# A change to a kernel

A Trainium2 kernel in raw Bass. Each change is traced through the code before it is run; then its result is given, and at the end why.

## The inputs

From the reference program:

~~~python
kernel_name = 'mk_gnn_resnorm_d2_gnn_r32_5ffcd7'
_drawn_inputs = setup_inputs
def setup_inputs(seed: int=0):
    np.random.seed(seed)
    _w = jnp.asarray
    def _rec_inputs():
        import jax
        import jax.numpy as jnp
        _gk = jax.random.key(seed)
        x = -0.000202 + 1 * jax.random.normal(jax.random.fold_in(_gk, 1), (3125, 128), jnp.float32)
        _s = jax.random.randint(jax.random.fold_in(_gk, 2), (50000,), 0, 3125, jnp.int32)
        _d = jax.random.randint(jax.random.fold_in(_gk, 3), (50000,), 0, 3125, jnp.int32)
        _loop = jnp.arange(3125, dtype=jnp.int32)
        src = jnp.concatenate([_s, _d, _loop])
        dst = jnp.concatenate([_d, _s, _loop])
        _o = jnp.argsort(dst, stable=True)
        src = src[_o]
        dst = dst[_o]
        return (x, src, dst)
    x, src, dst = _rec_inputs()
    def _L0_gnn_setup():
        import jax, jax.numpy as jnp
        import numpy as np
        K = 3
        ALPHA = 0.5
        key = jax.random.key(seed)
        k1, k2, k3, k4 = jax.random.split(key, 4)
        N, E, D_IN, D_OUT = (50000, 20000, 128, 128)
        h = jax.random.normal(k1, (N, D_IN), dtype=jnp.float32)
        W = jax.random.normal(k2, (D_OUT, D_IN), dtype=jnp.float32) * (1.0 / np.sqrt(D_IN))
        src = jax.random.randint(k3, (E,), 0, N, dtype=jnp.int64)
        dst = jax.random.randint(k4, (E,), 0, N, dtype=jnp.int64)
        return {'h': h, 'W': W, 'src': src, 'dst': dst}
    _L0_gnn_all = _L0_gnn_setup()
    _L0_gnn_in = {k: v for k, v in _L0_gnn_all.items() if k in ('W',)}
    del _L0_gnn_all
    def _L1_gnn_setup():
        import jax, jax.numpy as jnp
        import numpy as np
        N_NODES = 50000
        N_EDGES = 25000
        H = 128
        LN_EPS = 1e-05
        key = jax.random.key(seed)
        ks = jax.random.split(key, 8)
        x = jax.random.normal(ks[0], (N_NODES, H), dtype=jnp.float32)
        edge_index = jax.random.randint(ks[1], (2, N_EDGES), 0, N_NODES, dtype=jnp.int64)
        W1 = jax.random.normal(ks[2], (2 * H, H), dtype=jnp.float32) * 0.02
        b1 = jnp.zeros((H,), dtype=jnp.float32)
        W2 = jax.random.normal(ks[3], (H, 1), dtype=jnp.float32) * 0.02
        b2 = jnp.zeros((1,), dtype=jnp.float32)
        gamma = jnp.ones((H,), dtype=jnp.float32)
        beta = jnp.zeros((H,), dtype=jnp.float32)
        return {'x': x, 'edge_index': edge_index, 'W1': W1, 'b1': b1, 'W2': W2, 'b2': b2, 'gamma': gamma, 'beta': beta}
    _L1_gnn_all = _L1_gnn_setup()
    _L1_gnn_in = {k: v for k, v in _L1_gnn_all.items() if k in ('W1', 'b1', 'W2', 'b2', 'gamma', 'beta')}
    del _L1_gnn_all
    return {'x': x, 'src': src, 'dst': dst, 'L0_gnn_W': _L0_gnn_in['W'], 'L1_gnn_W1': _L1_gnn_in['W1'], 'L1_gnn_b1': _L1_gnn_in['b1'], 'L1_gnn_W2': _L1_gnn_in['W2'], 'L1_gnn_b2': _L1_gnn_in['b2'], 'L1_gnn_gamma': _L1_gnn_in['gamma'], 'L1_gnn_beta': _L1_gnn_in['beta']}
def setup_inputs(seed=0):
    import zlib
    import numpy as np
    out = dict(_drawn_inputs(seed))
    spreads = {'L1_gnn_b1': (0.0, 0.8), 'L1_gnn_gamma': (1.0, 0.2), 'L1_gnn_beta': (0.0, 0.1)}
    factors = {'L1_gnn_W1': 5.882, 'L1_gnn_W2': 5.657}
    for name, (base, spread) in spreads.items():
        noise = np.random.default_rng([zlib.crc32(name.encode()), seed]).standard_normal(out[name].shape)
        drawn = base * np.exp(spread * noise) if base else spread * noise
        out[name] = jnp.asarray(drawn.astype(out[name].dtype))
    for name, factor in factors.items():
        out[name] = (out[name] * factor).astype(out[name].dtype)
    return out
~~~

## The kernel

This version passes the check below. Parts that the changes do not touch are left out, as marked.

~~~python
import concourse.bass as bass
from concourse import mybir
from contextlib import ExitStack
def gnn_kernel(nc, x, src, dst, w0, w1, b1, w2, b2, gamma, beta, out):
    f32, i32 = mybir.dt.float32, mybir.dt.int32
    f16, f8 = mybir.dt.float16, mybir.dt.float8e4
    ALU, ACT = mybir.AluOpType, mybir.ActivationFunctionType
    ET = mybir.EngineType
    P = 128
    N, D = x.shape
    E = src.shape[0]
    NB = -(-N // P)
    NPAD = NB * P
    JW = 20
    CODES = NB * JW
    TPB = 4
    BPS = 4
# ... lines 18 to 20 left out
    T = SB * TPS
    NBAT = SB * BPS
# ... lines 23 to 25 left out
    QR = P // BPS
# ... lines 27 to 35 left out
    GT = 2 * TPB
    OFF_MAX = JW - TW
    KW = 4
    AWAY = 128.0
    MW = NB * TW
# ... lines 41 to 43 left out
    POOLED = 25
    BATCHES_POOLED = POOLED * BPS
    FIRST_BLOCK = 12
    DENSE = NB - FIRST_BLOCK
# ... lines 48 to 50 left out
    HD = P // 2
    BUCKETS = NB + 1
# ... lines 53 to 58 stand in the diff
    TOTAL = UNITS * DENSE
    STEPS = TOTAL + LEAD + 3
    assert BUCKETS % 2 == 0 and UNITS >= 13 and BATCHES_POOLED <= STEPS - 3 - RAMP and UNITS * 8 <= P
# ... lines 62 to 70 left out
        return sum(b is not None for b in batch_at[0:max(s + 1, 0)])
# ... lines 72 to 86 left out
        return next((hs for hs in range(HALF_BLOCKS) if sorted_at(hs) + lag == s), None)
# ... lines 88 to 95 left out
    with ctx:
        def sb(name, shape, dt):
            return ctx.enter_context(nc.sbuf_tensor(name, shape, dt))
        def sem(name):
            return ctx.enter_context(nc.semaphore(name))
        bank = [ctx.enter_context(nc.psum_tensor(f"bank{i}", [P, 512], f32)) for i in range(8)]
        src_table = nc.dram_tensor("src_table", (NPAD, 2 * D), f32, kind="Internal").ap()
# ... lines 103 to 109 stand in the diff
        hx = hx_words[:, 0:NB * D].rearrange("p (b k) -> p b k", k=D)
        ys_words = sb("ys", [P, max(NB * D, 2 * TB * P)], f32)
# ... lines 112 to 120 left out
        def carve(block, taken, sizes, dt=f32):
            words = 1
            for n in sizes:
                words *= n
            words = words // 2 if dt == f16 else words
            view = block[:, taken[0]:taken[0] + words]
            taken[0] += words
            view = view.bitcast(dt) if dt != f32 else view
            if len(sizes) == 1:
                return view
            if len(sizes) == 2:
                return view.rearrange("p (a b) -> p a b", b=sizes[1])
            return view.rearrange("p (a b c) -> p a b c", b=sizes[1], c=sizes[2])
        aggT = sb("aggT", [P, max(NPAD, TB * P)], f32)
        taken = [0]
# ... lines 136 to 139 left out
        qwin = [carve(region, taken, [2 * D], f16) for _ in range(2)]
        ohJ = [carve(region, taken, [TPS // 2, JW, 2], f16) for _ in range(2)]
        reused = taken[0]
        turned_hot = [carve(region, taken, [8 * P], f16) for _ in range(3)]
        slots_here = [carve(region, taken, [8 * P], f16) for _ in range(3)]
        hot = [carve(region, taken, [2, HD, 2], f16) for _ in range(2)]
        hot_weights = [carve(region, taken, [4, HD, 2], f16) for _ in range(3)]
        hot_end = taken[0]
        y_rows = [carve(region, taken, [2, 4 * D], f16) for _ in range(4)]
# ... lines 149 to 152 left out
        q_pair = [carve(region, taken, [2, D], f16) for _ in range(2)]
# ... lines 154 to 157 left out
        taken = [reused]
# ... lines 159 to 164 left out
        taken = [0]
# ... lines 166 to 182 left out
        scaled_high = carve(u1_words, [3 * T + NBAT], [NBAT])
        code = sb("code", [P, T], f16)
# ... lines 185 to 190 stand in the diff
        basebc = sb("basebc", [P, NBAT], f32)
        base = {k: sb(f"base{k}", [1, NBAT + 4], i32) for k in (0, 4)}
        rowid = sb("rowid", [P, SB], f32)
        step_f = sb("step_f", [P, NBAT], f32)
        one = sb("one", [P, 1], f32)
        iota = sb("iota", [P, 512], f16)
        twice = sb("twice", [P, MW, 2], f16)
        ident = sb("ident", [P, P], f32)
        ones = sb("ones", [1, P], f32)
        place = sb("place", [P, 1], f32)
# ... lines 201 to 210 left out
        stage = sb("stage", [P, GT * MW + 2 * GT * P + 2 * NB * KW], f32)
        one_hots = ((stage, 0), (stage, stage_words), (aggT, TB * P), (hx_words, 0), (hx_words, stage_words))
        M, L, K = [], [], []
        for block, first in one_hots:
# ... lines 215 to 220 left out
        taken = [0]
# ... lines 222 to 225 left out
        key_hot = [carve(stage, taken, [NB + 1, REACH], f16) for _ in range(2)]
        running = carve(stage, taken, [NB + 1, REACH], f16)
        G_last = carve(stage, sorted_end, [TPS - G_FIRST, 4 * D], f16)
# ... lines 229 to 237 stand in the diff
        dst_here = [carve(stage, taken, [REACH], f16) for _ in range(2)]
        place_here = carve(stage, taken, [REACH], f16)
        half_ids = carve(stage, taken, [HALF_BLOCKS])
# ... lines 241 to 245 left out
        taken = [0]
        loads = [carve(aggT, taken, [2, NB + 1, REACH], f16) for _ in range(2)]
        place_hot = carve(aggT, taken, [REACH // 2, P, 2], f16)
        turned_slots = [carve(aggT, taken, [P], f16) for _ in range(DENSE)]
        assert taken[0] <= NPAD
        KEYS_FROM = NB - -(-2 * T // D)
        taken = [KEYS_FROM * D]
# ... lines 253 to 256 left out
        taken = [0]
# ... lines 258 to 262 left out
        taken = [0]
# ... lines 264 to 304 left out
        verdict_sums = sb("verdict_sums", [P, 3], f32)
        flag_f = sb("flag_f", [1, 3], f32)
# ... lines 307 to 336 left out
        hop_psum = sem("hop_psum")
# ... lines 338 to 352 left out
        y_split = sem("y_split")
        pq_split = sem("pq_split")
        high_part = sem("high_part")
        p_tabled = [sem(f"p_tabled{i}") for i in range(2)]
        q_tabled = [sem(f"q_tabled{i}") for i in range(2)]
# ... lines 358 to 360 left out
        ohT_ready = sem("ohT_ready")
        s_psum = sem("s_psum")
# ... lines 363 to 378 left out
        sort_set = sem("sort_set")
# ... lines 380 to 382 left out
        q_loaded = [sem(f"q_loaded{i}") for i in range(2)]
# ... lines 384 to 390 left out
        slots_copied = sem("slots_copied")
        slots_stored = sem("slots_stored")
        slots_loaded = [sem(f"slots_loaded{i}") for i in range(3)]
# ... lines 394 to 396 left out
        turned_ready = sem("turned_ready")
        pair_psum = sem("pair_psum")
# ... lines 399 to 401 left out
        parts_copied = sem("parts_copied")
# ... lines 403 to 406 left out
        flag_ready = sem("flag_ready")
# ... lines 408 to 424 left out
        chain = {n: sem(f"chain_{n}") for n in (
            "prep", "hop0", "hop1", "hop2", "norm", "verdict", "last", "s_set", "s_edges", "s_nodes", "s_last",
            "keys", "rows", "sort")}
        block = ctx.enter_context(nc.Block())
        def chained(eng, name, before, length):
            done = [0]
            def link(ins=None):
                if ins is None:
                    assert done[0] == length, (name, done[0])
                    return
                done[0] += 1
                ins.then_inc(chain[name], 1)
                eng.wait_ge(chain[name], before + done[0])
            return link
        def load_four(engine, table, n, most):
            _, vals = nc.values_load_multi_w_load_instructions(
                table[0:1, bass.ds(n * BPS, BPS)], engines=[engine], min_val=0, max_val=most,
                skip_runtime_bounds_check_because="targets lie in 0..N-1, padding is N, places are clamped")
            return vals
# ... lines 444 to 448 left out
        def in_pairs(eng, body, first, end, peeled=1):
# ... lines 450 to 511 left out
        def _(sp):
            whole, full = E // (P * P), (E % (P * P)) // P
            at = whole * P * P
            sp.wait_ge(pads_set, 2)
            for a, ap in enumerate((src, dst)):
# ... lines 517 to 522 left out
                if E % P:
                    sp.dma_start(rows[full:full + 1, a, whole, 0:E % P],
                                 ap[at + full * P:E].rearrange("(p i) -> p i", p=1)).then_inc(idx_loaded, 16)
# ... lines 526 to 529 left out
            sp.dma_start(xs[0:N - whole * P, whole, :], x[whole * P:N, :]).then_inc(x_loaded, 16)
            sp.dma_start(w0s[:, :], w0).then_inc(w_loaded, 16)
            sp.dma_start(w1s[:, :, :], w1.rearrange("(a k) j -> k a j", a=2)).then_inc(w_loaded, 16)
            for i, a in enumerate((b1, w2.rearrange("k o -> (k o)"), gamma, beta)):
                sp.dma_start(vec[:, i, :], a.rearrange("(o k) -> o k", o=1).broadcast_to([P, D]))\
                  .then_inc(w_loaded, 16)
# ... lines 536 to 549 stand in the diff
                    sp.wait_ge(y_split, c + 1)
                    sp.dma_start(src_split[c * P:(c + 1) * P, 2 * D:4 * D], y_table[:, c, :]).then_inc(y_tabled[p], 16)
                if c < 2:
                    return
                sp.wait_ge(pq_split, c - 1)
                sp.dma_start(src_split[(c - 2) * P:(c - 1) * P, 0:2 * D], p_table[:, c - 2, :]).then_inc(p_tabled[p], 16)
                sp.dma_start(tgt_split[(c - 2) * P:(c - 1) * P, :].rearrange("p (a k) -> p a k", a=2),
                             q16[p][:, :, :]).then_inc(q_tabled[p], 16)
            for s in range(2 * NB):
                hs = sort_of(s, 6)
# ... lines 560 to 611 stand in the diff
            for g, (b0, b_end) in enumerate(LAST_GROUPS):
                sp.wait_ge(res_ready, g + 1)
                whole = min(b_end, N // P)
# ... lines 615 to 622 left out
            with where_needed(sp):
# ... lines 624 to 627 left out
                sp.dma_start(xs[0:N - whole * P, whole, :], x[whole * P:N, :]).then_inc(x_loaded, 16)
# ... lines 629 to 631 left out
                def general_tables(b):
                    sp.wait_ge(s_rows_ready, b + 1)
                    hold(sp, b)
                    here = bass.ds(b * P, P)
                    sp.dma_start(src_table[here, 0:D], Ps[0][:, :]).then_inc(s_rows_tabled, 16)
                    sp.dma_start(src_table[here, D:2 * D], t1[0][:, :]).then_inc(s_rows_tabled, 16)
                    sp.dma_start(tgt_table[here, :], Qs[0][:, :]).then_inc(s_rows_tabled, 16)
                over_blocks(sp, general_tables)
                def general_store(b):
# ... lines 641 to 643 left out
                    sp.dma_start(out[bass.ds(b * P, size), :], res[0][0:size, 0, :]).then_inc(s_stored, 16)
# ... lines 645 to 647 left out
        def _(g):
            nc.gpsimd.memset(rows[:, 0, E // (P * P):TB, :], NPAD + P).then_inc(pads_set, 1)
            nc.gpsimd.memset(rows[:, 1, E // (P * P):TB, :], N).then_inc(pads_set, 1)
            nc.gpsimd.memset(xs[:, NB - 1, :], 0.0).then_inc(pads_set, 1)
            nc.gpsimd.memset(ident[:, :], 0.0).then_inc(consts_set, 1)
            nc.gpsimd.iota(iota[:, :], pattern=[[1, 512]], base=0, channel_multiplier=0,
                           allow_small_or_imprecise_dtypes=True)
# ... lines 655 to 660 stand in the diff
                           allow_small_or_imprecise_dtypes=True)
            nc.gpsimd.iota(first_targets[:, :], pattern=[[0, 1]], base=FIRST_BLOCK * P, channel_multiplier=HD,
                           allow_small_or_imprecise_dtypes=True)
            g.wait_ge(consts_set, 1)
            nc.gpsimd.affine_select(out=ident[:, :], in_=ident[:, :], compare_op=ALU.not_equal, fill=1.0,
                                    base=0, pattern=[[-1, P]], channel_multiplier=1).then_inc(consts_set, 1)
# ... lines 667 to 669 left out
            nc.gpsimd.memset(count_bytes[:, :, N:NPAD], 0).then_inc(pads_cleared, 1)
# ... lines 671 to 678 left out
            link(nc.gpsimd.affine_select(out=fold[:, 0:P], in_=fold[:, 0:P], compare_op=ALU.is_gt, fill=0.0,
                                         base=0, pattern=[[1, P]], channel_multiplier=-1))
            link(nc.gpsimd.tensor_copy(earlier[:, :], fold[:, 0:P]))
            nc.gpsimd.tensor_copy(ident16[:, :], ident[:, :]).then_inc(ident16_set, 1)
            def sort_keys(hs):
# ... lines 684 to 686 left out
                at = g.value_load(starts[0:1, hs:hs + 1], min_val=0, max_val=T - REACH)
                here = bass.ds(at, REACH)
                if hs >= 2:
                    g.wait_ge(loads_ready, hs - 1)
                    g.wait_ge(chain["sort"], 4 * (hs - 2) + 1)
# ... lines 692 to 696 left out
            def sort_loads(hs):
                g.wait_ge(keyed, hs + 1)
                g.wait_ge(chain["sort"], 4 * hs + 1)
                if hs >= 2:
                    g.wait_ge(slots_psum, hs - 1)
                for i, load in enumerate((dst_here, src_here)):
                    z = nc.gpsimd.tensor_tensor(loads[hs % 2][:, i, :, :], key_hot[hs % 2][:, :, :],
# ... lines 704 to 710 stand in the diff
                    nc.gpsimd.memset(widest[:, NBAT - 1:NBAT], float(JW - 1))
                    link(nc.gpsimd.tensor_scalar(widest[:, 0:NBAT - 1], step_f[:, 1:NBAT], float(JW - 1), None, ALU.min))
# ... lines 713 to 740 left out
            def sort_ahead(first, end):
                for hs in range(first, end):
                    if hs >= 2:
                        sort_loads(hs - 2)
                    if hs < HALF_BLOCKS:
                        sort_keys(hs)
                    if 3 <= hs < 12:
# ... lines 748 to 763 stand in the diff
                if c < NB:
                    g.wait_ge(y_ready, c + 1)
# ... lines 766 to 768 left out
                    nc.gpsimd.tensor_tensor(y_table[:, c, D:2 * D], blk(ys, c), y_table[:, c, 0:D], ALU.subtract)\
                      .then_inc(y_split, 1)
# ... lines 771 to 775 left out
                if b >= 2:
                    g.wait_ge(q_tabled[p], 8 * (b - p))
# ... lines 778 to 782 left out
                nc.gpsimd.tensor_tensor(q16[p][:, 1, :], Qs[p][:, :], q16[p][:, 0, :], ALU.subtract)\
                  .then_inc(pq_split, 1)
            for c in range(NB + 2):
                split(c, c % 2)
                for hs in range(ahead, HALF_BLOCKS + 2):
# ... lines 788 to 794 stand in the diff
                g.wait_ge(y_tabled[p], 16 * ((NB + 1 - p) // 2))
            def gather(n):
                g.wait_ge(inow_ready, n + 1)
                if n == 2:
                    g.wait_ge(hop_psum, 3 * NB)
# ... lines 800 to 816 left out
            with where_needed(g):
                g.wait_ge(res_ready, len(LAST_GROUPS))
                nc.gpsimd.iota(s_node[:, :], pattern=[[1, NPAD]], base=0, channel_multiplier=0,
                               allow_small_or_imprecise_dtypes=True).then_inc(chain["s_set"], 1)
# ... lines 821 to 844 left out
        def _(dve):
# ... lines 846 to 1060 left out
            def sort_places(hs):
                if hs:
                    dve.wait_ge(slots_psum, hs)
                nc.vector.tensor_tensor(
                    place_hot[:, :, :, :], twice[:, 1:P + 1, :].unsqueeze(1).broadcast_to([P, REACH // 2, P, 2]),
                    place_here[:, :].rearrange("p (a t) -> p a t", t=2).unsqueeze(2)
                    .broadcast_to([P, REACH // 2, P, 2]), ALU.is_equal).then_inc(placed, 1)
            def judge_input(s):
                AX = mybir.AxisListType
                half, left = NB // 2, N - (NB - 1) * P
                if s == 0:
# ... lines 1072 to 1078 stand in the diff
                                            apply_absolute_value=True)
                if s == 2:
                    nc.vector.tensor_reduce(largest[:, half:NB - 1], xs[:, half:NB - 1, :], AX.X, ALU.max,
# ... lines 1082 to 1111 left out
            def hop0(c, p):
                norms, features = not (is_static(c) and c >= NB), not (is_static(c) and c == 0)
                here, last = bass.ds(c, 1), bass.ds(c - 1, 1)
# ... lines 1115 to 1207 left out
            nc.vector.tensor_scalar_min(idx[:, :], idxf[:, :], float(NPAD - 1)).then_inc(idx_ready, 1)
            for q in range(BPS):
                nc.vector.tensor_scalar(rowid[q * QR:(q + 1) * QR, :], basebc[q * QR:(q + 1) * QR, q:NBAT:BPS],
# ... lines 1211 to 1217 stand in the diff
                dve.wait_ge(batch_high, b + 1)
                nc.vector.scalar_tensor_tensor(
                    out=relu_low[BATCH][b % 2][:, :], in0=bank[b % 2][:, :], scalar=0.0, in1=relu_high[BATCH][b % 2][:, :],
                    op0=ALU.max, op1=ALU.subtract).then_inc(batch_low, 1)
            def split_weights(s):
                dve.wait_ge(w_ready, scored_steps(s))
                here = slice(columns_at(s)[0] // 2, columns_at(s)[1] // 2)
                nc.vector.tensor_tensor(
                    weight_parts[s % 2][:, here, 1, :], weights[s % 2][:, :].rearrange("p (a t) -> p a t", t=2)[:, here, :],
                    weight_parts[s % 2][:, here, 0, :], ALU.subtract).then_inc(weights_split, 1)
                dve.wait_ge(weights_split, scored_steps(s))
            def spread_weights(s, b):
# ... lines 1230 to 1232 left out
                nc.vector.tensor_tensor(
# ... lines 1234 to 1236 left out
                    weight_parts[s % 2][:, 0:TPB // 2, :, :].unsqueeze(3).broadcast_to([P, TPB // 2, 2, JW, 2]), ALU.mult).then_inc(ohw_ready, 1)
            def add_sums(b, q, first_target):
# ... lines 1239 to 1243 left out
                at = aggT[:, bass.ds(first_target, JW)]
                nc.vector.tensor_tensor(at, bank[2][:, 0:JW], at, ALU.add).then_inc(agg_added, 1)
            def targets(n, p):
                dve.wait_ge(win_loaded[p], 16 * BPS * (n - p) + 32 * BPS)
                if n >= 2:
                    dve.wait_ge(s_psum, (n - 1) * BPS)
                nc.vector.tensor_scalar(ohT[p][:, :], dstb[p][:, :], rowid[:, n:n + 1], None,
                                        ALU.is_equal).then_inc(ohT_ready, 1)
                if n >= 2:
                    dve.wait_ge(ohw_ready, (n - 1) * BPS)
                nc.vector.tensor_tensor(
                    ohJ[p][:, :, :, :], twice[:, 0:JW, :].unsqueeze(1).broadcast_to([P, TPS // 2, JW, 2]),
                    jT[:, n * TPS:(n + 1) * TPS].rearrange("p (a t) -> p a t", t=2).unsqueeze(2)
# ... lines 1257 to 1270 stand in the diff
                    dve.wait_ge(hot_weighed, u - 1)
                nc.vector.tensor_tensor(
                    hot[u % 2][:, :, :, :], marks[:, :, :, :],
                    slots[:, i * UNITS + m, :, :].unsqueeze(2).broadcast_to([P, 2, HD, 2]),
                    ALU.is_equal).then_inc(hot_ready, 1)
# ... lines 1276 to 1280 left out
            def weigh_pair(s, u):
# ... lines 1282 to 1284 left out
                nc.vector.tensor_tensor(
# ... lines 1286 to 1288 left out
                    ALU.mult).then_inc(hot_weighed, 1)
            def take_block(i):
                dve.wait_ge(parts_folded, i + 1)
                dve.wait_ge(agg_psum, batches_summed(FOLD_STEP + i * UNITS))
                nc.vector.tensor_tensor(att[:, i, :], bank[2][:, P:2 * P], ys[:, FIRST_BLOCK + i, :], ALU.add)\
                    .then_inc(att_taken, 1)
            def attend(s, b, after, first):
# ... lines 1296 to 1309 left out
                if s and (batch_at[s - 1] is not None or unit_at(s - 1) is not None):
                    split_weights(s - 1)
                    if batch_at[s - 1] is not None:
# ... lines 1313 to 1321 stand in the diff
                    b0, b_end = GROUPS[i]
                    nc.vector.tensor_tensor(y_beta[:, b0:b_end, :], ys[:, b0:b_end, :],
                                            vec[:, BETA:BETA + 1, :].broadcast_to([P, b_end - b0, D]), ALU.add)
# ... lines 1325 to 1328 left out
            def judge_landed():
                link = chained(dve, "verdict", 0, 7)
                AX = mybir.AxisListType
                left = N - (NB - 1) * P
                link(nc.vector.scalar_tensor_tensor(
                    out=landed_marks[:, :], in0=slots[:, :, :, :].rearrange("p m i t -> p (m i t)"), scalar=0.5,
                    in1=units[:, 0:1].broadcast_to([P, DENSE * UNITS * 4]), op0=ALU.is_gt, op1=ALU.mult,
                    accum_out=landed[:, 0:1]))
                nc.vector.tensor_reduce(verdict[:, 1:2], indeg[:, :], AX.X, ALU.add)
                nc.vector.tensor_reduce(excess[:, 2:3], indeg[:, :], AX.X, ALU.max)
                nc.vector.tensor_reduce(excess[:, 1:2], indeg[:, 0:NB - 1], AX.X, ALU.min, negate=True)
                nc.vector.tensor_scalar(excess[0:left, 5:6], indeg[0:left, NB - 1:NB], -1.0, 1.0, ALU.mult, ALU.add)
                link(nc.vector.tensor_reduce(verdict[:, 3:4], indeg[:, FIRST_BLOCK:NB], AX.X, ALU.add))
                nc.vector.tensor_scalar(excess[:, 1:2], excess[:, 1:2], 1.0, None, ALU.add)
                nc.vector.tensor_scalar(excess[:, 3:4], excess[:, 3:4], X_MAX, None, ALU.subtract)
                nc.vector.tensor_scalar(excess[:, 4:5], excess[:, 4:5], X_MIN, None, ALU.add)
                nc.vector.tensor_scalar(excess[:, 7:8], excess[:, 7:8], W2_MAX, None, ALU.subtract)
                link(nc.vector.tensor_scalar(excess[:, 2:3], excess[:, 2:3], DEGREE_LIMIT, None, ALU.subtract))
                link(nc.vector.tensor_reduce(verdict[:, 0:1], excess[:, :], AX.X, ALU.max))
                link(nc.vector.tensor_scalar(verdict[:, 0:1], verdict[:, 0:1], 0.0, None, ALU.is_gt))
                link(nc.vector.tensor_tensor(verdict_sums[:, 2:3], landed[:, 0:1], verdict[:, 3:4], ALU.subtract))
                link(nc.vector.tensor_copy(verdict_sums[:, 0:2], verdict[:, 0:2]))
# ... lines 1351 to 1363 stand in the diff
                after = None if s == 0 or batch_at[s - 1] is None else batch_at[s - 1] + 1
                if after is not None and after % BPS == 0:
                    first = load_four(ET.DVE, base[4], after // BPS, N)
# ... lines 1367 to 1380 left out
            def scales(rnd, g, m):
# ... lines 1382 to 1385 left out
                nc.vector.scalar_tensor_tensor(
                    out=fms[rnd][g % 2][:, 0:m], in0=fmv[rnd][g % 2][:, 0:m, 0], scalar=-1.0,
                    in1=frs[rnd][g % 2][:, 0:m], op0=ALU.mult, op1=ALU.mult).then_inc(fscale_ready[rnd], 1)
# ... lines 1389 to 1421 left out
        def _(pe):
# ... lines 1423 to 1452 left out
            at = [None]
            def counts(g, i):
# ... lines 1455 to 1459 left out
                for c in range(2):
                    b = 2 * g + c
                    begin, end = is_static(b) and b == 0, is_static(b) and b == BATCHES - 1
                    window = bank[(2 * i + c) % BPS][:, 0:CODES].rearrange("p (h j) -> p h j", j=JW)
# ... lines 1464 to 1536 left out
            def turn_slots(hs, s):
# ... lines 1538 to 1542 left out
                here = slice(64 * t, 64 * t + BUCKETS)
# ... lines 1544 to 1589 left out
            def scored(n, p, q):
# ... lines 1591 to 1605 left out
                z.then_inc(s_psum, 1)
# ... lines 1607 to 1626 left out
            def sums(n, q, taken):
# ... lines 1628 to 1633 stand in the diff
                    pe.wait_ge(att_taken, taken)
                for i in range(m):
                    for y_half, w_half in ((0, 0), (0, 1), (1, 0)):
# ... lines 1637 to 1641 left out
            def source_block(u, i):
                at, m = divmod(u, UNITS)
                h = m + UNITS * i
                return h if h < NB else FIRST_BLOCK + at
# ... lines 1646 to 1654 stand in the diff
                for a in range(2):
                    h = source_block(u, a)
                    for half in range(2):
# ... lines 1658 to 1664 left out
                z.then_inc(pair_psum, 1)
# ... lines 1666 to 1673 left out
            def sum_pair(u):
                at, m = divmod(u, UNITS)
                pe.wait_ge(hot_weighed, u + 1)
                pe.wait_ge(rows_copied, 2 * u + 2)
                if m == 0 and at:
# ... lines 1679 to 1697 stand in the diff
                if b is not None:
                    scored(b // BPS, b // BPS % 2, b % BPS)
                if 0 <= u < TOTAL:
                    fetch_pair(u)
# ... lines 1702 to 1709 stand in the diff
                    pe.wait_ge(agg_added, batches_summed(s - 1))
# ... lines 1711 to 1719 stand in the diff
            pe.wait_ge(agg_added, BATCHES_POOLED)
            fold_parts(DENSE - 1)
            pe.wait_ge(agg_added, BATCHES_POOLED)
            pe.wait_ge(att_taken, DENSE)
# ... lines 1724 to 1730 left out
            with where_needed(pe):
                for k in PASSES:
                    if k:
                        pe.wait_ge(s_drained, k)
                    else:
                        pe.wait_ge(chain["s_set"], 2)
# ... lines 1737 to 1767 left out
        def _(act):
# ... lines 1769 to 1790 left out
            for nth, to, extra in ((3, key_of, None), (4, dst_of, one)):
                for h, (k0, k1) in enumerate(HALVES):
# ... lines 1793 to 1796 left out
                    else:
                        z = nc.scalar.activation(to[:, k0 * P:end], bank[6 + h][:, 0:end - k0 * P], ACT.Identity,
                                                 bias=extra[:, 0:1])
# ... lines 1800 to 1803 left out
            def to_count(n):
                first = load_four(ET.Activation, base[0], n, N)
# ... lines 1806 to 1816 left out
            for n, (b0, b_end) in enumerate(GROUPS):
                act.wait_ge(scaled, n + 1)
                nc.scalar.copy(U[0][:, b0:b_end, 0:D], hx[:, b0:b_end, :]).then_inc(upper_ready, 1)
# ... lines 1820 to 1822 left out
            def first_sums(b, p):
                act.wait_ge(hop_psum, b + 1)
# ... lines 1825 to 1827 left out
                nc.scalar.copy(t1[p][:, :], bank[p][:, D:2 * D])
                nc.scalar.copy(indeg[:, bass.ds(b, 1)], bank[p][:, 2 * D:2 * D + 1])
                nc.scalar.sqrt(irt[:, bass.ds(b, 1)], bank[p][:, 2 * D:2 * D + 1]).then_inc(inroot_ready, 1)
# ... lines 1831 to 1838 stand in the diff
                nc.scalar.copy(slots[:, i * UNITS:(i + 1) * UNITS, :, t],
                               bank[5 if s < 2 * NB else 3][:, 0:BUCKETS].rearrange("p (i m) -> p m i", i=2))\
# ... lines 1841 to 1853 left out
            def node(c, p):
                if not (is_static(c) and c < 2):
# ... lines 1856 to 1859 left out
                    nc.scalar.copy(yT[:, :], bank[7][:, 0:P]).then_inc(yT_ready, 1)
                if not (is_static(c) and c >= NB):
# ... lines 1862 to 1865 left out
                    nc.scalar.copy(x3T[:, :], bank[4][:, 0:P]).then_inc(x3T_ready, 1)
# ... lines 1867 to 1891 left out
            def pair_relu(u):
                act.wait_ge(pair_psum, u + 1)
# ... lines 1894 to 1897 left out
            def sigmoids(s):
# ... lines 1899 to 1903 left out
                first, end = columns_at(s)
                nc.scalar.activation(weights[s % 2][:, first:end], bank[6][:, first:end], ACT.Sigmoid, bias=b2s[:, 0:1])
                nc.scalar.activation(weight_parts[s % 2][:, first // 2:end // 2, 0, :],
                                     bank[6][:, first:end].rearrange("p (a t) -> p a t", t=2), ACT.Sigmoid,
                                     bias=b2s[:, 0:1]).then_inc(w_ready, 1)
            def copy_rows(u):
                for a in range(2):
# ... lines 1911 to 1913 left out
                    nc.scalar.copy(y_rows[u % 4][:, a, :], bank[3 + a][:, :]).then_inc(rows_copied, 1)
            def copy_parts(i):
# ... lines 1916 to 1922 stand in the diff
                if i is not None:
# ... lines 1924 to 1932 left out
            def deviation(rnd, g, m):
# ... lines 1934 to 1936 left out
                nc.scalar.activation(fsd[rnd][g % 2][:, 0:m], fmv[rnd][g % 2][:, 0:m, 1], ACT.Sqrt,
                                     bias=eps[:, 0:1]).then_inc(fdev_ready[rnd], 1)
            def normalise(rnd, g, m, to, source, done):
                act.wait_ge(fscale_ready[rnd], g + 1)
                for i in range(m):
                    z = nc.scalar.activation(to[:, i, :], source[:, i, :], ACT.Identity,
                                             bias=fms[rnd][g % 2][:, i:i + 1], scale=frs[rnd][g % 2][:, i:i + 1])
# ... lines 1944 to 1994 left out
~~~

## The check

Each version is built for the chip and then run in the instruction-level simulator with its race detector on. The run must end, and the outputs must be finite and agree with the reference within bounds. A version can fail by a data race, a semaphore race, a deadlock, NaN or inf, wrong values, a read of memory that it has not written, or a refusal by the build. The simulator fills memory that was never written with NaN and refuses most reads of bytes that still belong to an earlier tile.

## Change 1, to the kernel above

~~~diff
--- before.py
+++ after.py
@@ -53,6 +53,7 @@
     UNITS = BUCKETS // 2
     REACH = 20
     HALF_BLOCKS = 2 * DENSE
+    STORED = 16 * 8
     APART = 1024.0
     LEAD = 3
     RAMP = 12
@@ -103,7 +104,7 @@
         tgt_table = nc.dram_tensor("tgt_table", (NPAD, D), f32, kind="Internal").ap()
         src_split = nc.dram_tensor("src_split", (NPAD, 4 * D), f16, kind="Internal").ap()
         tgt_split = nc.dram_tensor("tgt_split", (NPAD, 2 * D), f16, kind="Internal").ap()
-        slot_rows = nc.dram_tensor("slot_rows", (DENSE, UNITS, 8 * P), f16, kind="Internal").ap()
+        slot_rows = nc.dram_tensor("slot_rows", (DENSE, UNITS, 2, 8 * P), f16, kind="Internal").ap()
         xs_words = sb("xs", [P, NB * D], f32)
         xs = xs_words[:, :].rearrange("p (b k) -> p b k", k=D)
         hx_words = sb("hx", [P, max(NB * D, 3 * TB * P)], f32)
@@ -185,6 +186,8 @@
         low = sb("low", [P, T], f16)
         high = sb("high", [P, T], f16)
         pass_on = sb("pass_on", [P, NBAT], f16)
+        upper_targets = sb("upper_targets", [P, P], f16)
+        half_offset = sb("half_offset", [P, 1], f32)
         places = sb("places", [1, NBAT * MOVED], i32)
         jT = sb("jT", [P, T], f32)
         idx = sb("idx", [P, T], i32)
@@ -229,9 +232,9 @@
         assert sorted_end[0] <= taken[0]
         slots = carve(stage, taken, [DENSE * UNITS, 2, 2], f16)
         earlier = carve(stage, taken, [P], f16)
-        att_parts = carve(stage, taken, [4 * D])
-        fold = carve(stage, taken, [3 * HD])
-        row_no = carve(stage, taken, [2])
+        att_parts = carve(stage, taken, [2, 2, HD])
+        fold = carve(stage, taken, [P])
+        row_no = carve(stage, taken, [1])
         units = carve(stage, taken, [2], f16)
         key_here = [carve(stage, taken, [REACH], f16) for _ in range(2)]
         src_here = [carve(stage, taken, [REACH], f16) for _ in range(2)]
@@ -536,14 +539,40 @@
             sp.dma_start(w2_column[:, 0:1], w2).then_inc(w_loaded, 16)
             sp.dma_start(b2s[:, :], b2.rearrange("(o k) -> o k", o=1).broadcast_to([P, 1]))\
               .then_inc(w_loaded, 16)
+            def targets_of(i):
+                here = (FIRST_BLOCK + i) * P
+                if i >= 2:
+                    sp.wait_ge(pair_psum, (i - 1) * UNITS)
+                for half in range(2):
+                    sp.dma_start(q_pair[i % 2][half * HD:(half + 1) * HD, :, :],
+                                 tgt_split[here:here + P, half * D:(half + 1) * D]
+                                 .rearrange("(a r) k -> r a k", a=2)).then_inc(q_loaded[i % 2], 16)
+            def load_slots(u):
+                i, m = divmod(u, UNITS)
+                if u >= 3:
+                    sp.wait_ge(turned_ready, u - 2)
+                for h in range(2):
+                    sp.dma_start(slots_here[u % 3][h * HD:(h + 1) * HD, :],
+                                 slot_rows[i, m:m + 1, h, :].broadcast_to([HD, 8 * P])).then_inc(slots_loaded[u % 3], 16)
+            def first_loads():
+                sp.wait_ge(hop_psum, 3 * NB)
+                sp.wait_ge(q_tabled[FIRST_BLOCK % 2], 16 * (FIRST_BLOCK // 2 + 1))
+                sp.wait_ge(slots_stored, STORED * HALF_BLOCKS)
+                load_slots(0)
+                targets_of(0)
+                load_slots(1)
+                load_slots(2)
             def store_slots(hs):
                 i, t = divmod(hs, 2)
                 sp.wait_ge(slots_copied, hs + 1)
-                for a in range(2):
-                    for k in range(2):
-                        first = 64 * t + (2 * (1 - a) + k) * UNITS
-                        at = ((2 * a + k) * 2 + t) * P
-                        sp.dma_start(slot_rows[i, :, at:at + P], turned_slots[i][first:first + UNITS, :])\
+                for k in range(2):
+                    first, at = 64 * t + (2 + k) * UNITS, (2 * k + t) * P
+                    for h in range(2):
+                        sp.dma_start(slot_rows[i, :, h, at:at + P], turned_slots[i][first:first + UNITS, :])\
+                          .then_inc(slots_stored, 16)
+                    first, at = 64 * t + k * UNITS, (4 + 2 * k + t) * P
+                    for h, lists in enumerate((turned_slots[i], upper_targets)):
+                        sp.dma_start(slot_rows[i, :, h, at:at + P], lists[first:first + UNITS, :])\
                           .then_inc(slots_stored, 16)
             def tables(c, p):
                 if c < NB:
@@ -560,52 +589,36 @@
                 if hs is not None:
                     store_slots(hs)
             for c in range(NB + 2):
+                if c == NB + 1:
+                    first_loads()
                 tables(c, c % 2)
                 hs = sort_of(2 * NB + c, 6)
                 if hs is not None:
                     store_slots(hs)
             for p in range(2):
                 sp.wait_ge(q_tabled[p], 16 * ((NB + 1 - p) // 2))
-            sp.wait_ge(hop_psum, 3 * NB)
-            def window(n, p):
-                if n >= 2:
-                    sp.wait_ge(ohT_ready, n - 1)
-                    sp.wait_ge(s_psum, (n - 1) * BPS)
-                first = load_four(ET.SP, base[0], n, N)
-                for q in range(BPS):
-                    sp.dma_start(qwin[p][q * QR:(q + 1) * QR, :], tgt_split[bass.ds(first[q], QR), :])\
+            window_first = [None]
+            def window_half(n, p, half):
+                if half == 0:
+                    if n >= 2:
+                        sp.wait_ge(ohT_ready, n - 1)
+                        sp.wait_ge(s_psum, (n - 1) * BPS)
+                    window_first[0] = load_four(ET.SP, base[0], n, N)
+                for q in range(half * BPS // 2, (half + 1) * BPS // 2):
+                    sp.dma_start(qwin[p][q * QR:(q + 1) * QR, :], tgt_split[bass.ds(window_first[0][q], QR), :])\
                       .then_inc(win_loaded[p], 16)
-                for q in range(BPS):
                     at = n * (BPS * BE) + q * BE
                     sp.dma_start(dstb[p][q * QR:(q + 1) * QR, :],
                                  dst[at:at + BE].rearrange("(o e) -> o e", o=1)
                                  .broadcast_to([QR, BE])).then_inc(win_loaded[p], 16)
-            def targets_of(i):
-                here = (FIRST_BLOCK + i) * P
-                if i >= 2:
-                    sp.wait_ge(pair_psum, (i - 1) * UNITS)
-                for half in range(2):
-                    sp.dma_start(q_pair[i % 2][half * HD:(half + 1) * HD, :, :],
-                                 tgt_split[here:here + P, half * D:(half + 1) * D]
-                                 .rearrange("(a r) k -> r a k", a=2)).then_inc(q_loaded[i % 2], 16)
-            def load_slots(u):
-                i, m = divmod(u, UNITS)
-                if u >= 3:
-                    sp.wait_ge(turned_ready, u - 2)
-                sp.dma_start(slots_here[u % 3][:, :], slot_rows[i, m:m + 1, :].broadcast_to([P, 8 * P]))\
-                  .then_inc(slots_loaded[u % 3], 16)
-            targets_of(0)
-            sp.wait_ge(slots_stored, 64 * HALF_BLOCKS)
-            load_slots(0)
             for s in range(STEPS):
                 b = batch_at[s]
-                if s + 1 < TOTAL:
+                if 2 < s + 1 < TOTAL:
                     load_slots(s + 1)
-                if s == 1:
-                    window(0, 0)
-                    window(1, 1)
-                if b is not None and b % BPS == 0 and 2 <= b // BPS + 1 < POOLED:
-                    window(b // BPS + 1, (b // BPS + 1) % 2)
+                if 2 <= s < 6:
+                    window_half((s - 2) // 2, (s - 2) // 2, s % 2)
+                if b is not None and b % BPS < 2 and 2 <= b // BPS + 1 < POOLED:
+                    window_half(b // BPS + 1, (b // BPS + 1) % 2, b % BPS)
                 i = due(s, UNITS - 7, UNITS, DENSE - 1)
                 if i is not None:
                     targets_of(i + 1)
@@ -655,6 +668,7 @@
             nc.gpsimd.memset(ones[:, :], 1.0)
             nc.gpsimd.memset(eps[:, :], LN_EPS)
             nc.gpsimd.memset(one[:, :], 1.0)
+            nc.gpsimd.memset(half_offset[:, :], float(HD))
             nc.gpsimd.iota(twice[:, :, :], pattern=[[1, MW], [0, 2]], base=0, channel_multiplier=0,
                            allow_small_or_imprecise_dtypes=True)
             nc.gpsimd.iota(place[:, :], pattern=[[0, 1]], base=0, channel_multiplier=1,
@@ -704,7 +718,7 @@
                                                 load[hs % 2][:, :].unsqueeze(1).broadcast_to([P, NB + 1, REACH]), ALU.mult)
                 z.then_inc(loads_ready, 1)
             def judge(part):
-                link = chained(g, "keys", 6 + 2 * part, 2)
+                link = chained(g, "keys", 5 + 2 * part, 2)
                 if part == 0:
                     nc.gpsimd.tensor_scalar(excess[:, 6:7], basebc[:, BATCHES_POOLED:BATCHES_POOLED + 1], -1.0,
                                             float(FIRST_BLOCK * P), ALU.mult, ALU.add)
@@ -748,16 +762,10 @@
                         judge(hs - 3)
             ahead = next(hs for hs in range(HALF_BLOCKS) if sorted_at(hs) >= 2 * NB + 7)
             sort_ahead(0, 1)
-            link = chained(g, "keys", 5, 1)
-            nc.gpsimd.memset(fold[:, 0:HD], 0.0)
-            nc.gpsimd.tensor_tensor(fold[:, HD:2 * HD], ident[:, 0:HD], ident[:, HD:P], ALU.add)
-            nc.gpsimd.memset(fold[:, 2 * HD:3 * HD], 0.0)
             nc.gpsimd.iota(marks[:, :, :, :], pattern=[[0, 2], [1, HD], [0, 2]], base=1, channel_multiplier=0,
                            allow_small_or_imprecise_dtypes=True)
             nc.gpsimd.memset(units[:, :], 1.0)
-            nc.gpsimd.tensor_scalar(row_no[:, 0:1], place[:, :], 1.0, None, ALU.add)
-            link(nc.gpsimd.tensor_scalar(row_no[:, 1:2], place[:, :], float(HD), -float(HD), ALU.is_ge, ALU.mult))
-            nc.gpsimd.tensor_tensor(row_no[:, 1:2], row_no[:, 1:2], row_no[:, 0:1], ALU.add).then_inc(sort_set, 1)
+            nc.gpsimd.tensor_scalar(row_no[:, :], place[:, :], 1.0, None, ALU.add).then_inc(sort_set, 1)
             sort_ahead(1, ahead)
             split_at = [0]
             def split(c, p):
@@ -788,7 +796,7 @@
                     if sorted_at(hs) == 2 * NB + 7 + c - 2:
                         sort_ahead(hs, hs + 1)
             g.wait_ge(slots_psum, HALF_BLOCKS)
-            g.wait_ge(slots_stored, 64 * HALF_BLOCKS)
+            g.wait_ge(slots_stored, STORED * HALF_BLOCKS)
             nc.gpsimd.memset(aggT[:, 0:NPAD], 0.0).then_inc(sums_zeroed, 1)
             for p in range(2):
                 g.wait_ge(p_tabled[p], 16 * ((NB + 1 - p) // 2))
@@ -1072,7 +1080,7 @@
                     nc.vector.memset(largest[:, NB - 1:NB], 1.0)
                     nc.vector.memset(excess[:, 5:6], 0.0)
                 if s == 48:
-                    dve.wait_ge(chain["keys"], 6 + 18)
+                    dve.wait_ge(chain["keys"], 5 + 18)
                     nc.vector.tensor_reduce(excess[:, 0:1], worst[:, :], AX.X, ALU.max)
                 if s == 1:
                     nc.vector.tensor_reduce(largest[:, 0:half], xs[:, 0:half, :], AX.X, ALU.max,
@@ -1211,7 +1219,6 @@
                                         place[q * QR:(q + 1) * QR, 0:1], float(-q * QR), ALU.add, ALU.add)
             for c in range(NB + 3):
                 hop2(c, c % 2)
-            dve.wait_ge(pq_split, NB)
             dve.wait_ge(slots_ready, HALF_BLOCKS)
             dve.wait_ge(sort_set, 1)
             def batch_rest(b):
@@ -1257,14 +1264,11 @@
                     .broadcast_to([P, TPS // 2, JW, 2]),
                     ALU.is_equal)
             def turn_pair(u):
-                dve.wait_ge(slots_loaded[u % 3], 16 * (u // 3 + 1))
+                dve.wait_ge(slots_loaded[u % 3], 32 * (u // 3 + 1))
                 if u >= 3:
                     dve.wait_ge(rows_psum, 2 * (u - 2))
-                for a in range(2):
-                    z = nc.vector.tensor_scalar(turned_hot[u % 3][:, a * 4 * P:(a + 1) * 4 * P],
-                                                slots_here[u % 3][:, a * 4 * P:(a + 1) * 4 * P],
-                                                row_no[:, a:a + 1], None, ALU.is_equal)
-                z.then_inc(turned_ready, 1)
+                nc.vector.tensor_scalar(turned_hot[u % 3][:, :], slots_here[u % 3][:, :], row_no[:, 0:1], None,
+                                        ALU.is_equal).then_inc(turned_ready, 1)
             def mark_pair(u):
                 i, m = divmod(u, UNITS)
                 if u >= 2:
@@ -1313,9 +1317,7 @@
                         spread_weights(s - 1, batch_at[s - 1])
                     if unit_at(s - 1) is not None:
                         weigh_pair(s - 1, u - 1)
-                if s == 0:
-                    judge_landed()
-                if s == 4:
+                if s == 8:
                     raise_flag()
                 i = due(s, 20, 2, len(GROUPS))
                 if i is not None:
@@ -1351,13 +1353,14 @@
             def raise_flag():
                 link = chained(dve, "verdict", 7, 4)
                 dve.wait_ge(verdict_psum, 1)
-                nc.vector.tensor_copy(flag_f[:, 0:1], bank[7][0:1, 0:1])
-                nc.vector.tensor_scalar(flag_f[:, 1:2], bank[7][0:1, 1:2], float(E), None, ALU.not_equal)
-                link(nc.vector.tensor_scalar(flag_f[:, 2:3], bank[7][0:1, 2:3], 0.0, None, ALU.not_equal))
+                nc.vector.tensor_copy(flag_f[:, 0:1], bank[2][0:1, 0:1])
+                nc.vector.tensor_scalar(flag_f[:, 1:2], bank[2][0:1, 1:2], float(E), None, ALU.not_equal)
+                link(nc.vector.tensor_scalar(flag_f[:, 2:3], bank[2][0:1, 2:3], 0.0, None, ALU.not_equal))
                 link(nc.vector.tensor_tensor(flag_f[:, 0:1], flag_f[:, 0:1], flag_f[:, 1:2], ALU.add))
                 link(nc.vector.tensor_tensor(flag_f[:, 0:1], flag_f[:, 0:1], flag_f[:, 2:3], ALU.add))
                 link(nc.vector.tensor_scalar_min(flag_f[:, 0:1], flag_f[:, 0:1], 1.0))
                 nc.vector.tensor_copy(flag[:, :], flag_f[:, 0:1]).then_inc(flag_ready, 1)
+            judge_landed()
             first = None
             for s in range(STEPS):
                 b = batch_at[s]
@@ -1628,6 +1631,8 @@
                 b = n * BPS + q
                 m = tiles_of(b)
                 pe.wait_ge(ohw_ready, b + 1)
+                if b == 0:
+                    pe.wait_ge(flag_ready, 1)
                 if b:
                     pe.wait_ge(agg_added, b)
                 if taken:
@@ -1646,9 +1651,11 @@
             def fetch_pair(u):
                 at = u // UNITS
                 pe.wait_ge(turned_ready, u + 1)
+                if at == 0:
+                    latest = max(source_block(u, 0), source_block(u, 1))
+                    pe.wait_ge(y_split, latest + 1)
+                    pe.wait_ge(pq_split, latest + 1)
                 if u % UNITS == 0:
-                    pe.wait_ge(y_split, NB)
-                    pe.wait_ge(pq_split, NB)
                     pe.wait_ge(q_loaded[at % 2], 32 * (at // 2 + 1))
                 if u:
                     pe.wait_ge(pair_low, u)
@@ -1679,19 +1686,19 @@
                     pe.wait_ge(parts_copied, at)
                 for i in range(2):
                     for t in range(2):
-                        z = nc.tensor.matmul(
-                            bank[7][:, t * 2 * D:(t + 1) * 2 * D],
-                            hot_weights[u % 3][:, 2 * i:2 * i + 2, :, t].rearrange("p a r -> p (a r)"),
-                            y_rows[u % 4][:, i, t * 2 * D:(t + 1) * 2 * D],
-                            start=m + i + t == 0, stop=m == UNITS - 1 and i + t == 2, skip_group_check=True)
+                        for y_half in range(2):
+                            z = nc.tensor.matmul(
+                                bank[7][:, t * P:t * P + (2 - y_half) * HD],
+                                y_rows[u % 4][:, i, (2 * t + y_half) * D:(2 * t + y_half + 1) * D],
+                                hot_weights[u % 3][:, 2 * i:2 * i + 2 - y_half, :, t],
+                                start=m + i + t + y_half == 0, stop=m == UNITS - 1 and i + t + y_half == 3,
+                                skip_group_check=True)
                 z.then_inc(bucket_summed, 1)
             def fold_parts(i):
                 pe.wait_ge(parts_copied, i + 1)
-                for half in range(2):
-                    for a in range(2):
-                        z = nc.tensor.matmul(bank[2][:, P:2 * P], fold[:, (1 - half) * HD:(1 - half) * HD + P],
-                                             att_parts[:, (2 * half + a) * D:(2 * half + a + 1) * D],
-                                             start=half + a == 0, stop=half + a == 2)
+                for part in range(2):
+                    z = nc.tensor.matmul(bank[2][:, P:2 * P], att_parts[:, part, :, :].rearrange("p t r -> p (t r)"), ident[:, :],
+                                         start=part == 0, stop=part == 1)
                 z.then_inc(parts_folded, 1)
             for s, b in enumerate(batch_at):
                 u = s - LEAD
@@ -1702,8 +1709,6 @@
                 if s:
                     add_features(s - 1)
                 if 0 <= u - 3 < TOTAL:
-                    if u == 3:
-                        pe.wait_ge(flag_ready, 1)
                     sum_pair(u - 3)
                 i = due(s, FOLD_STEP, UNITS, DENSE - 1)
                 if i is not None:
@@ -1711,9 +1716,9 @@
                     fold_parts(i)
                 if b is not None and b >= 3:
                     sums((b - 3) // BPS, (b - 3) % BPS, blocks_folded(s - 1))
-                if s == 2:
+                if s == 6:
                     pe.wait_ge(chain["verdict"], 7)
-                    nc.tensor.matmul(bank[7][0:1, 0:3], one[:, :], verdict_sums[:, :], start=True, stop=True)\
+                    nc.tensor.matmul(bank[2][0:1, 0:3], one[:, :], verdict_sums[:, :], start=True, stop=True)\
                       .then_inc(verdict_psum, 1)
             for b in range(BATCHES_POOLED - 3, BATCHES_POOLED):
                 sums(b // BPS, b % BPS, DENSE - 1)
@@ -1831,8 +1836,13 @@
             def copy_lists(hs, s):
                 i, t = divmod(hs, 2)
                 act.wait_ge(slots_psum, hs + 1)
-                nc.scalar.copy(turned_slots[i][64 * t:64 * t + 2 * BUCKETS, :],
-                               bank[7 if s < 2 * NB else 3][0:2 * BUCKETS, 0:P]).then_inc(slots_copied, 1)
+                here = bank[7 if s < 2 * NB else 3]
+                if hs:
+                    act.wait_ge(slots_stored, STORED * hs)
+                nc.scalar.activation(upper_targets[64 * t:64 * t + BUCKETS, :], here[0:BUCKETS, 0:P], ACT.Identity,
+                                     bias=half_offset[0:BUCKETS, 0:1])
+                nc.scalar.copy(turned_slots[i][64 * t:64 * t + 2 * BUCKETS, :], here[0:2 * BUCKETS, 0:P])\
+                  .then_inc(slots_copied, 1)
             def copy_slots(hs, s):
                 i, t = divmod(hs, 2)
                 act.wait_ge(slots_turned, hs + 1)
@@ -1916,7 +1926,8 @@
                 act.wait_ge(bucket_summed, (i + 1) * UNITS)
                 if i:
                     act.wait_ge(parts_folded, i)
-                nc.scalar.copy(att_parts[:, :], bank[7][:, :]).then_inc(parts_copied, 1)
+                nc.scalar.copy(att_parts[:, :, :, :], bank[7][:, 0:2 * P].rearrange("p (t a r) -> p a t r", t=2, a=2))\
+                  .then_inc(parts_copied, 1)
             for s, b in enumerate(batch_at):
                 u = s - LEAD
                 i = due(s, FOLD_STEP - 1, UNITS, DENSE - 1)
~~~

### Trace

1. Hunks in order.
 - STORED = 128. `slot_rows` gains an axis of 2.
 - New `upper_targets` (256 B per partition) and `half_offset` (4 B).
 - `att_parts`, `fold` and `row_no` shrink inside `stage`.
 - SP: `targets_of` and `load_slots` move up and `first_loads` is new. `store_slots` issues 8 DMAs, and windows load in halves.
 - GpSimd: `half_offset` memset, keys chain base 5, the fold matrix is gone, STORED waits.
 - DVE: base 5, the `pq_split` wait is gone, one `turn_pair` op, `judge_landed` before step 0, `raise_flag` at s=8 from bank 2.
 - PE: flag wait in `sums`, per-block waits in `fetch_pair`, transposed `sum_pair`, new `fold_parts`, verdict in bank 2 at s=6.
 - ACT: `copy_lists` also writes `upper_targets`, and `copy_parts` permutes.

2. Constants: NB=25, BUCKETS=26, UNITS=13, FIRST_BLOCK=12, DENSE=13, HALF_BLOCKS=26, TOTAL=169, STEPS=175.

3. Slot layout. For k=0,1, sources come from rows 64t+(2+k)*13 and go to columns (2k+t)*128 in both halves h. Targets come from rows 64t+13k and go to columns (4+2k+t)*128, with h=0 from `turned_slots` and h=1 from `upper_targets`. The old code used the same column positions. Eight destinations times two values of t cover all 1024 columns for both h, so every loaded byte is written.

4. Do the compared values match? Formerly partitions 64 and up compared a target with place+1-64. Now the target is raised by `half_offset`=64 and compared with place+1. A target of 1..64 becomes 65..128, the same match. An empty slot 0 becomes 64, and no partition of 64..127 has place+1=64. All are exact in fp16.

5. `upper_targets` is one buffer for all hs. ACT waits `slots_stored, STORED * hs`. Each `store_slots` issues 2*(2+2)=8 DMAs, 128 counts, and the stores of hs are issued only after `slots_copied` hs+1. So the wait names exactly all issued DMAs, and neither a data race nor an ambiguous count arises. `half_offset` is written just after `one` on GpSimd, before the `consts_set` increment; ACT uses `one` as a bias earlier. Its wait line is left out.

6. Can this new ACT wait close a cycle with SP? SP stores hs-1 at sorted_at(hs-1)+6. Below step 50 SP does nothing else in that loop, so no cycle. In the third hop `tables(c)` waits on `y_split`, which needs ACT's `node(c)`. ACT's lag for `copy_lists` and the spacing of `sorted_at` are left out. A spacing of one step with a small lag would block; a wider one would not. This stays open.

7. `first_loads` runs at c=26, before `tables(26)`. It waits for 128*26 counts, so the last store must be at c<=25. The schedule is unprinted. The `q_tabled[0]` wait is 16*7=112, for block 12, the seventh even block. Could later DMAs supply that count? GpSimd waits `8 * (b - p)` before splitting b=14, which is 112, so the DMA for b=14 starts only after those seven landed. Not ambiguous. No GpSimd split needs the tables issued after c=26: b=24 needs 192, blocks 0..22, issued by c=24.

8. `slots_here` and `q_pair` are now written before blocks 23 and 24 are fully tabled. The old SP code waited for all of `q_tabled` but never for `p_tabled` or `y_tabled`. Overlap with `q16` or Qs would sit in the omitted lines that allocate them, which decide it.

9. Loads: u=0,1,2 come from `first_loads`, then `2 < s + 1` gives u=3 at s=2 with `turned_ready` 1. The last is u=168 at s=167. Two DMAs give 32 per round, matching `32 * (u // 3 + 1)`, and one round is in flight per semaphore.

10. Windows: n=0 loads at s=2,3 and n=1 at s=4,5. Later n=b//4+1 loads at b%4=0,1. Eight DMAs total 128, matching 64*(n-p)+128. Half 1 follows half 0's waits on the same queue and reuses its loaded values. `tgt_split` is complete because both full `q_tabled` waits precede the step loop.

11. Keys chain: one link was removed, so 6 becomes 5 in `judge` and 6+18 becomes 5+18 in DVE. These agree. `row_no` is one op that carries `sort_set`.

12. DVE lost `pq_split, NB`. PE replaces it: u=0 reads blocks 0 and 13 and waits for 14; u=11 reads 11 and 24 and waits for 25; u=12 reads 12 twice. Later units are covered by 25. PE in `fetch_pair` may now run before the last splits, but `turned_ready` comes after every DVE `hop2`, so DVE's PSUM reads are done. ACT's projection reads, if any, are in left-out lines.

13. `sum_pair`: lhsT is `y_rows` [128,128]; rhs is weight parts (a,r), 128 or 64 columns. The output is [d, t*128+a*64+r]. y_half=1 adds only to a=0, columns t*128..+64, dropping low times low, which is negligible. The start at m+i+t+y_half=0 clears the bank's bits; the t=1 columns find clear bits and overwrite, as the Trainium skill's PSUM page describes. Stop at sum 3 is the last matmul. All fits in 256 columns.

14. `copy_parts` maps (t a r) to (a t r), so `att_parts[:, part]` is [d, (t r)]. With `ident` as rhs the output is [(t r), d], summed over the parts. This equals the old fold, with both operands fp32.

15. Verdict in bank 2. PE writes at s=6 after `sum_pair(0)`, which waits on `rows_copied`, later on ACT than its node reads. Would `sums(0)` come first and deadlock on `flag_ready`? It runs when b=3. `BATCHES_POOLED <= STEPS - 3 - RAMP` with RAMP=12 suggests a late start, though `batch_at` is unprinted. DVE raises at s=8, after the weighing that PE's s=6 needs. `fold_parts(0)` needs `hot_weighed` 13, which DVE issues after its bank 2 read, and `parts_copied` from ACT.

16. `judge_landed` earlier: `slots_ready` 26 and `sort_set` precede it, the keys wait is at step 48, and `indeg` belongs to finished hops. The chain lengths, 7 and 4, are unchanged.

17. Weighing: arithmetic, counts and flags close. The riskiest new access is ACT's rewrite of `upper_targets`, closed against a race by `act.wait_ge(slots_stored, STORED * hs)`. What remains is a hang through the unprinted sort schedule, or an overlap in the unprinted lines. No printed line shows a fault, so a pass is forecast.

Verdict before the run: it passes the check (chance of passing: 73 in 100).

### Result

The version passed the check.

## Why change 1 passed

A near version failed with a semaphore race:

~~~text
SemaphoreRace: Activation (I-25896) waits for semaphore $204 slots_stored >= 128, which can be met by SP (I-71) (incremented it to 16), SP (I-72) (incremented it to 32), SP (I-73) (incremented it to 48), SP (I-74) (incremented it to 64), SP (I-75) (incremented it to 80), SP (I-76) (incremented it to 96), SP (I-77) (incremented it to 112), SP (I-78) (incremented it to 128) and also by SP (I-80) (incremented it to 144), SP (I-81) (incremented it to 160), SP (I-82) (incremented it to 176), SP (I-83) (incremented it to 192), SP (I-84) (incremented it to 208), SP (I-85) (incremented it to 224), SP (I-86) (incremented it to 240), SP (I-87) (incremented it to 256): on hardware the wait may pass aft [cut]
~~~

From that version to this one:

~~~diff
--- before.py
+++ after.py
@@ -1838,6 +1838,6 @@
                 act.wait_ge(slots_psum, hs + 1)
                 here = bank[7 if s < 2 * NB else 3]
-                if hs >= 2:
-                    act.wait_ge(slots_stored, STORED * (hs - 1))
+                if hs:
+                    act.wait_ge(slots_stored, STORED * hs)
                 nc.scalar.activation(upper_targets[64 * t:64 * t + BUCKETS, :], here[0:BUCKETS, 0:P], ACT.Identity,
                                      bias=half_offset[0:BUCKETS, 0:1])
~~~

The change makes one buffer, `upper_targets`, serve all 26 half-blocks. ACT rewrites it in `copy_lists` while SP's DMAs of earlier half-blocks may still read it.

All these DMAs count on one semaphore, `slots_stored`: 8 per half-block, 128 counts. Half-block hs uses the rows from `64 * t`, so it collides only with hs-2. The near version therefore waited for `STORED * (hs - 1)` from hs=2 on.

At hs=2 that is 128, as in the message. By then `slots_copied` has reached 2, so SP may have issued the stores of half-block 1 as well. I-71 to I-78 make up the first 128, and I-80 to I-87 carry the count to 256. On the chip each DMA adds its 16 in parts, as its engines finish. Early parts of the second group can thus fill the count while a DMA of the first group still reads the rows.

This version waits for `STORED * hs`. The stores of hs are issued only after `sp.wait_ge(slots_copied, hs + 1)`, which ACT signals after this wait. The target is then the sum of everything issued, and only full completion can reach it. The rule comes from the message and from the Trainium skill's DMA page on two DMAs in flight that share a semaphore.

The trace in hindsight. The forecast was right. Step 5 decided it: 2*(2+2)=8 DMAs, 128 counts, and a wait that "names exactly all issued DMAs". That is the property which the near version lacked. Step 17 names the same line.



Steps 6, 7, 8 and 15 rested on left-out lines or a guess: the sort schedule, the lines that allocate `q16` and Qs, and the start of `batch_at`. The pass settles that the new ACT wait closes no cycle with SP, that `first_loads` at c=26 is not stuck, that `flag_ready` does not block the first `sums`, and that the checker met no overlap fault in the carves. It settles nothing about timing on a chip.

To carry over. When a change adds a wait on a semaphore that several DMA groups share, check that every increment which the target does not count is ordered after the wait or after the increments that it counts. Otherwise the target, even one that names the right group for the buffer, can be met by parts of a later group.
